# A change to a kernel

A Trainium2 kernel in raw Bass. Each change is traced through the code before it is run; then its result is given, and at the end why.

## The inputs

From the reference program:

~~~python
kernel_name = 'mk_gnn_ffn_d2_gnn_r16_ad7b88'
~~~

The reference program's inputs, by name, type and shape:

~~~text
x: float32 [6250, 256]
src: int32 [100000]
dst: int32 [100000]
edge_weight: float32 [100000]
L0_gnn_W: float32 [256, 256]
L0_gnn_bias: float32 [256]
L0_gnn_gamma: float32 [256]
L0_gnn_beta: float32 [256]
L0_ffn_attention_mask: float32 [8, 1, 1, 256]
L0_ffn_wr: float32 [256, 1]
L0_ffn_br: float32 [1]
L0_ffn_w1: float32 [256, 1024]
L0_ffn_b1: float32 [1024]
L0_ffn_w2: float32 [1024, 256]
L0_ffn_b2: float32 [256]
L1_gnn_W1: float32 [256, 256]
L1_gnn_b1: float32 [256]
L1_gnn_W2: float32 [256, 256]
L1_gnn_b2: float32 [256]
L1_gnn_eps: float32 [1]
L1_gnn_offset: float32 [256]
L1_gnn_scale: float32 [256]
L1_ffn_Wr: float32 [256, 8]
L1_ffn_br: float32 [8]
L1_ffn_ln_g: float32 [8, 256]
L1_ffn_ln_b: float32 [8, 256]
L1_ffn_W1: float32 [8, 256, 1024]
L1_ffn_b1: float32 [8, 1024]
L1_ffn_W2: float32 [8, 1024, 256]
L1_ffn_b2: float32 [8, 256]
~~~

## The kernel

This version passes the check below. Parts that the changes do not touch are left out, as marked.

~~~python
from contextlib import ExitStack, contextmanager
import concourse.bass as bass
from concourse import mybir
ALU = mybir.AluOpType
ACT = mybir.ActivationFunctionType
AX = mybir.AxisListType
F32 = mybir.dt.float32
I32 = mybir.dt.int32
U32 = mybir.dt.uint32
F32R = mybir.dt.float32r
BF16 = mybir.dt.bfloat16
P = 128
# ... lines 13 to 18 left out
EP = 125
EJ = E // EP
GC = 20
NG = EJ // GC
EG = 5
RUN = 8
TP, TB = 50, 25
RUNS_D = -(-(GC * EP + NT * (RUN - 1)) // (RUN * P))
SLOT_C = RUNS_D * RUN
BIG = 8192
CHUNKS = -(-(E + NT * (RUN - 1)) // P)
SLOTS = CHUNKS + NT - 1
TRASH = P * CHUNKS
RECORDS = TRASH + RUNS_D * P * RUN
# ... lines 33 to 41 left out
NE = 8
# ... lines 43 to 50 left out
assert EP * EJ == E and NG * GC == EJ and RUNS_D * RUN * P < BIG and CHUNKS % GSEM == 0 and SLOTS % GB == 0 and RING % GSEM == 0 and NT % GROUP == 0 and GROUPS % 2 == 1
LN_EPS = 1e-5
assert E + NT * (RUN - 1) <= NT * GB * P and CHUNKS <= NT * GB and NT - 1 < RING
assert STEPS - 1 >= NT and GB * (STEPS - 1) >= (GB + 1) * (NT - 1)
assert RUN == 8 and P == 128 and RUNS_D <= 4 and NG <= P and NG % EG == 0 and NT <= TP == 2 * TB
class Steps:
    def __init__(self, engine, sem):
        self.engine, self.sem, self.base, self.n = engine, sem, 0, 0
# ... lines 59 to 73 left out
def build(nc, x, src, dst, edge_weight, g0_w, g0_bias, g0_gamma, g0_beta, f0_wr_in, f0_br, f0_w1, f0_b1_in, f0_w2, f0_b2_in,
          g1_w1, g1_b1, g1_w2, g1_b2, g1_eps, g1_offset, g1_scale, m_wr, m_br, m_g, m_b, m_w1, m_b1, m_w2, m_b2, out):
    dram = lambda name, shape, dt=F32: nc.dram_tensor(name, shape, dt, kind="Internal").ap()
# ... lines 77 to 87 left out
    with ctx:
        def sem(name):
            return ctx.enter_context(nc.semaphore(name))
        def sb(name, shape, dt=F32, at=None):
            return (at or ctx).enter_context(nc.sbuf_tensor(name, shape, dt))
        s = Steps(nc.vector, sem("vector_step"))
        dma_open = sem("indirect_dma_open")
        psum = ctx.enter_context(nc.psum_tensor("psum", [P, 8, BANK], F32))
        X = sb("X", [P, NT + 1, D])
        ident = sb("ident", [P, P])
        columns = sb("columns", [P, P])
        before = sb("before", [P, P])
# ... lines 100 to 145 left out
            steps(dve.scalar_tensor_tensor(spread, spread, 0.25, spread, ALU.mult, ALU.mult))
            steps(dve.tensor_tensor(var, of[:, :, 2], of[:, :, 5], ALU.add))
            steps(dve.scalar_tensor_tensor(var, var, 1.0 / D, spread, ALU.mult, ALU.add))
        def row_moments(dve, steps):
            moments_of(dve, steps, slice(0, NT))
        var_ready, root_ready = sem("var_ready"), sem("root_ready")
        def row_rstd(dve, steps, eps, n):
            dve.tensor_scalar(rstd[:], moments[:, :, 1], eps, None, ALU.add).then_inc(var_ready, 1)
            dve.wait_ge(root_ready, n)
            steps(dve.reciprocal(rstd[:], rstd[:]))
        def row_root(act, n):
            act.wait_ge(var_ready, n)
            act.activation(rstd[:], rstd[:], ACT.Sqrt).then_inc(root_ready, 1)
        def normalise_tile(dve, to, rows, t):
            return dve.tensor_scalar(to, row(rows, t), moments[:, bass.ds(t, 1), 0], rstd[:, bass.ds(t, 1)],
                                     ALU.subtract, ALU.mult)
# ... lines 162 to 167 stand in the diff
            chunk_hot = at_early("chunk_hot", [P, 2, SLOTS], F32, 4 * SLOTS)
            rows = at_early("rows", [P, 7, 2 * P], F32, 6 * SLOTS)
            field_ints = at_early("field_ints", [P, 2, 4 * P], I32, 6 * SLOTS + 14 * P)
            src_i = here("src_i", [P, EJ], I32)
            dst_i = here("dst_i", [P, EJ], I32)
            fields = here("fields", [P, 2, EJ])
            code, w_e = fields[:, 0, :], fields[:, 1, :]
            tile_b = here("tile_b", [P, EJ], BF16)
            tile_i = code.bitcast(I32)
            hot = here("hot", [P, TP, EJ], BF16)
            base = here("base", [P, EJ])
            unit = here("unit", [P, 2 * TP], BF16)
            total_t, before_t, offset_t = (here(w, [P, NG]) for w in ("total_t", "before_t", "offset_t"))
            ranker, ranker_f = here("ranker", [P, P], BF16), here("ranker_f", [P, P])
            off_edges = here("off_edges", [P, 1])
            total = here("total", [P, TP])
# ... lines 184 to 187 left out
            tile_size, size_of_rank, end_of_rank, first_of_rank = (here(w, [P, TP]) for w in ("tile_size", "size_of_rank", "end_of_rank", "first_of_rank"))
# ... lines 189 to 195 left out
            slot_rank, slot_tile_f, ring_no, slot_lo, slot_hi, slot_row = (slot_columns[:, f, :] for f in range(6))
            chunk_of_slot = here("chunk_of_slot", [P, SLOT_COLUMNS])
            slot_rows = here("slot_rows", [3 * SLOT_COLUMNS, P], I32)
            shift = here("shift", [P, NT + 1])
            edges = here("edges", [P, 2 * (NT + 1)])
            spread = here("spread", [P, EG, 2 * (NT + 1)])
            slot_no = here("slot_no", [P, SLOT_COLUMNS])
            run_no = here("run_no", [P, RUNS_D])
            over = here("over", [P, EJ])
            passed = over[:, 0:SLOT_COLUMNS * NT].rearrange("p (k t) -> p k t", t=NT)
            passed_of = over[:, SLOT_COLUMNS * NT:2 * SLOT_COLUMNS * NT].rearrange("p (k t) -> p k t", t=NT)
            ring_start = here("ring_start", [P, CHUNKS // RING])
            moved = here("moved", [P, EG, RUNS_D])
            place = here("place", [P, NG, RUNS_D], I32)
            slot_i, row_i, high_i, column_i = (here(w, [P, 2, GC], I32) for w in ("slot_i", "row_i", "high_i", "column_i"))
            to_row = here("to_row", [P, 2, GC, P])
# ... lines 212 to 218 stand in the diff
            minus_mean = here("minus_mean", [P, NT])
            small_i = value[:].rearrange("p u j f c -> p (u j f c)").bitcast(I32)[:, 0:2 * P]
            in_column = value[:].rearrange("p u j f c -> p (u j f c)")[:, 2 * P:2 * P + EJ]
            upto = over[:]
            zero = to_row[:].rearrange("p u j q -> p (u j q)")
            words = 2 * RECORDS // P
            by_row = records.rearrange("(r f) -> r f", f=2)
            src_in, rest_in = sem("src_in"), sem("dst_and_weight_in")
            x_loaded = sem("x_loaded")
            pads_set = sem("pads_set")
            iota_done = sem("iota_done")
            zero_set = sem("zero_set")
            records_clear = sem("records_clear")
            consts_done, hot_done = sem("consts_done"), sem("hot_done")
            counts_made, counts_kept = sem("counts_made"), sem("counts_kept")
            COLUMN_TOTALS, GROUP_TOTALS, SUMS_OVER_GROUPS, RUNS_TURNED, RANKED_TILES, FIRSTS = 1, 2, 4, 5, 7, 8
            TILES_KEPT, GROUPS_KEPT, RUNS_KNOWN = 1, 2, 3
            hi_kept, lo_kept, bases_moved = sem("base_hi_kept"), sem("base_lo_kept"), sem("bases_moved")
            map_ready, map_turned, map_kept = sem("map_ready"), sem("map_turned"), sem("map_kept")
            map_moved, map_in, bounds_spread = sem("map_moved"), sem("map_in"), sem("slot_bounds_spread")
            tiles_ordered = sem("tiles_ordered")
            RANKS_KNOWN, FIRSTS_KNOWN = 1, 2
            spread_ready, edges_spread, placed = sem("spread_ready"), sem("edges_spread"), sem("placed")
            ranked, slots_read = sem("ranked"), sem("slots_read")
            to_row_ready = sem("to_row_ready")
            permuted, across_kept, turned, rec_kept = (sem(w) for w in ("permuted", "across_kept", "records_turned", "rec_kept"))
# ... lines 245 to 251 stand in the diff
            def column_counts(h):
                return psum[0:TP, h, 0:HALF]
            def chunk_groups(k):
# ... lines 255 to 260 stand in the diff
            def tiles_in(g):
                first = max(0, g - XN_FROM) * XN_PER
                return range(first, min(NT, first + XN_PER)) if g >= XN_FROM else range(0)
            @block.sync
            def _(sp):
                sp.dma_start(src_i[0:EP, :], src.rearrange("(p j) -> p j", j=EJ)).then_inc(src_in, 16)
                sp.dma_start(dst_i[0:EP, :], dst.rearrange("(p j) -> p j", j=EJ)).then_inc(rest_in, 16)
                sp.dma_start(w_e[0:EP], edge_weight.rearrange("(p j) -> p j", j=EJ)).then_inc(rest_in, 16)
                sp.wait_ge(pads_set, 1)
                sp.dma_start(X[:, 0:NT - 1, :], by_node(x)).then_inc(x_loaded, 16)
                sp.dma_start(X[0:NLAST, NT - 1, :], x[(NT - 1) * P:N, :]).then_inc(x_loaded, 16)
                sp.wait_ge(zero_set, 1)
                sp.dma_start(records.rearrange("(q c) -> q c", q=P), zero[:, 0:words]).then_inc(records_clear, 16)
                sp.wait_ge(hi_kept, 1)
                sp.dma_start(hot[EP:EP + 1, :, :], base_hi[0:TP, :]).then_inc(bases_moved, 16)
                sp.wait_ge(lo_kept, 1)
                sp.dma_start(hot[EP + 1:EP + 2, :, :], base_lo[0:TP, :]).then_inc(bases_moved, 16)
                for t in range(NT):
                    sp.wait_ge(xn_ready, t + 1)
                    sp.dma_start(table[0][t * P:(t + 1) * P, :], xn[:, t % 4, :]).then_inc(stored[t % 4], 16)
                sp.wait_ge(map_kept, 1)
# ... lines 282 to 288 left out
                for u in range(2):
                    sp.wait_ge(scattered[u], 16 * RUNS_D * (NG // 2))
                for u in range(4):
                    sp.wait_ge(stored[u], 16 * (NT // 4 + (u < NT % 4)))
                sp.wait_ge(map_in, 64)
            @block.gpsimd
            def _(pool):
                pool.memset(zero, 0.0).then_inc(zero_set, 1)
                pool.iota(small_i[:, 0:P], [[1, P]], base=0, channel_multiplier=0).then_inc(iota_done, 1)
                pool.iota(small_i[:, P:P + 1], [[0, 1]], base=0, channel_multiplier=1).then_inc(iota_done, 1)
                pool.iota(small_i[:, P + 8:P + 8 + SLOT_COLUMNS], [[P, SLOT_COLUMNS]], base=0, channel_multiplier=1).then_inc(iota_done, 1)
                pool.iota(small_i[:, P + 16:P + 16 + RUNS_D], [[P, RUNS_D]], base=0, channel_multiplier=1).then_inc(iota_done, 1)
                pool.wait_ge(records_clear, 16)
                def scatter(g):
                    if g % EG == 0:
                        pool.wait_ge(placed, g // EG + 1)
                    pool.wait_ge(rec_kept, g + 1)
                    if g >= 1:
                        pool.wait_ge(scattered[(g - 1) % 2], 16 * RUNS_D * ((g - 1) // 2 + 1))
                    pool.sem_inc(dma_open, 1)
# ... lines 309 to 315 stand in the diff
            def _(dve):
                dve.memset(X[:, NT - 1:NT + 1, :], 0.0).then_inc(pads_set, 1)
                dve.wait_ge(iota_done, 4)
                s(dve.tensor_copy(columns[:], small_i[:, 0:P]))
                s(dve.tensor_copy(part[:], small_i[:, P:P + 1]))
                s(dve.memset(unit[:], 0.0))
                s(dve.memset(unit[:, TP:TP + 1], 1.0))
                s(dve.memset(hot[0:EP, NT:TP, :], 0.0))
                s(dve.tensor_copy(slot_no[:], small_i[:, P + 8:P + 8 + SLOT_COLUMNS]))
                s(dve.tensor_copy(run_no[:], small_i[:, P + 16:P + 16 + RUNS_D]))
                s(dve.tensor_scalar(ident[:], columns[:], part[:, 0:1], None, ALU.is_equal))
                s(dve.tensor_scalar(before[:], columns[:], part[:, 0:1], None, ALU.is_gt))
                s(dve.memset(ones[:], 1.0))
                s(dve.tensor_scalar(last_nodes[:], part[:], float(NLAST), None, ALU.is_lt))
                dve.engine_nop().then_inc(consts_done, 1)
                s(dve.scalar_tensor_tensor(ranker_f[:], ident[:], float(BIG), before[:], ALU.mult, ALU.add))
                s(dve.tensor_scalar(off_edges[:], part[:], float(EP), None, ALU.is_ge))
# ... lines 333 to 339 left out
                s(dve.tensor_scalar(tile_i[0:EP, :], src_i[0:EP, :], 7, None, ALU.logical_shift_right))
                s(dve.tensor_copy(tile_b[0:EP, :], tile_i[0:EP, :]))
                for t in range(NT):
                    dve.tensor_scalar(hot[0:EP, t, :], tile_b[0:EP, :], float(t), None, ALU.is_equal).then_inc(hot_done, 1)
                dve.wait_ge(rest_in, 32)
                s(dve.tensor_scalar(src_i[0:EP, :], src_i[0:EP, :], P - 1, None, ALU.bitwise_and))
                s(dve.scalar_tensor_tensor(code[0:EP, :], dst_i[0:EP, :], float(P), src_i[0:EP, :], ALU.mult, ALU.add))
                dve.wait_ge(counts_made, COLUMN_TOTALS)
                for h in range(2):
                    s(dve.tensor_tensor_scan(upto[0:TP, h * HALF:(h + 1) * HALF], ones[0:TP, 0:1].to_broadcast([TP, HALF]), column_counts(h), 0.0,
                                             ALU.mult, ALU.add))
                ends = upto[0:TP, GC - 1:EJ:GC].rearrange("p (h g) -> p h g", h=2)
# ... lines 352 to 362 left out
                s(dve.tensor_scalar(padded_i[0:NG, :], total[0:NG, 0:NT], float(RUN - 1), None, ALU.add))
# ... lines 364 to 367 left out
                dve.tensor_scalar(run_slot[0:NG, 0:NT], first_run[0:NG, :], float(RUN), None, ALU.mult).then_inc(counts_kept, 1)
# ... lines 369 to 371 left out
                by_group = [TP, NG, GC]
                s(dve.tensor_tensor(base[0:TP].rearrange("p (g j) -> p g j", j=GC), in_column[0:TP].rearrange("p (g j) -> p g j", j=GC),
                                    offset_t[0:TP, :].unsqueeze(2).to_broadcast(by_group), ALU.add))
                dve.tensor_copy(base_hi[0:TP], base[0:TP]).then_inc(hi_kept, 1)
                dve.wait_ge(hi_kept, 1)
                dve.tensor_tensor(base_lo[0:TP], base[0:TP], base_hi[0:TP], ALU.subtract).then_inc(lo_kept, 1)
                dve.wait_ge(counts_made, SUMS_OVER_GROUPS)
                s(dve.tensor_scalar(tile_size_wide[0:NT, :], psum[0:NT, 3, 64:64 + P], float(RUN - 1), None, ALU.add))
                s(dve.scalar_tensor_tensor(size_order[0:NT, :], psum[0:NT, 3, 0:NT], 64.0, columns[0:NT, 0:NT], ALU.mult, ALU.add))
                s(dve.scalar_tensor_tensor(own_order[0:NT, :], psum[0:NT, 3, 64:65], 64.0, part[0:NT, :], ALU.mult, ALU.add))
                s(dve.tensor_scalar(smaller[0:NT, :], size_order[0:NT, :], own_order[0:NT, 0:1], 0.0, ALU.is_lt, ALU.add,
                                    accum_out=rank[0:NT, :]))
                dve.tensor_scalar(rank_hot[0:NT, :], columns[0:NT, 0:NT], rank[0:NT, 0:1], None, ALU.is_equal).then_inc(tiles_ordered, 1)
                dve.wait_ge(tiles_ordered, RANKS_KNOWN)
                dve.wait_ge(counts_made, RANKED_TILES)
                s(dve.tensor_copy(size_of_rank[:, 0:NT], psum[:, 3, 192:192 + NT]))
                s(dve.tensor_copy(rank_tile_f[:, 0:NT], psum[:, 3, 256:256 + NT]))
                s(dve.tensor_tensor_scan(end_of_rank[:, 0:NT], ones[:, 0:NT], size_of_rank[:, 0:NT], 0.0, ALU.mult, ALU.add))
                s(dve.tensor_tensor(first_of_rank[:, 0:NT], end_of_rank[:, 0:NT], size_of_rank[:, 0:NT], ALU.subtract))
                s(dve.scalar_tensor_tensor(smaller[0:NT, :], rank_hot[0:NT, :], 1.0, first_of_rank[0:NT, 0:NT], ALU.mult, ALU.mult,
# ... lines 392 to 397 stand in the diff
                s(dve.tensor_tensor(edges[0:NG, NT + 2:2 * NT + 2], shift[0:NG, 1:NT + 1], shift[0:NG, 0:NT], ALU.subtract))
                def spread_edges(k):
                    n = chunk_groups(k)
                    dve.tensor_tensor(spread[0:NG, 0:n, :], edges[0:NG, :].unsqueeze(1).to_broadcast([NG, n, 2 * (NT + 1)]),
                                      ident[0:NG, EG * k:EG * k + n].unsqueeze(2).to_broadcast([NG, n, 2 * (NT + 1)]),
                                      ALU.mult).then_inc(spread_ready, 1)
                def place_runs(k):
                    n = chunk_groups(k)
                    dve.wait_ge(edges_spread, k + 1)
                    of = psum[:, 7, 0:n * 2 * (NT + 1)].rearrange("p (g e) -> p g e", g=n)
                    four = [P, n, RUNS_D, NT + 1]
                    reached = over[:, 0:n * RUNS_D * (NT + 1)].rearrange("p (g d t) -> p g d t", g=n, d=RUNS_D)
                    s(dve.tensor_tensor(reached, of[:, :, 0:NT + 1].unsqueeze(2).to_broadcast(four),
                                        run_no[:].unsqueeze(1).unsqueeze(3).to_broadcast(four), ALU.is_le))
                    s(dve.tensor_tensor(reached, reached, of[:, :, NT + 1:2 * (NT + 1)].unsqueeze(2).to_broadcast(four), ALU.mult))
                    s(dve.tensor_reduce(moved[:, 0:n, :], reached, AX.X, ALU.add))
                    dve.scalar_tensor_tensor(place[:, EG * k:EG * k + n, :], run_no[:].unsqueeze(1).to_broadcast([P, n, RUNS_D]), float(RUN),
# ... lines 415 to 417 left out
                def order_slots():
                    s(dve.tensor_copy(end_i[:], end_of_rank[:, 0:NT]))
                    s(dve.tensor_scalar(end_i[:], end_i[:], 7, None, ALU.logical_shift_right))
                    s(dve.tensor_tensor(last_slot[:], end_i[:], columns[:, 0:NT], ALU.add))
# ... lines 422 to 427 left out
                    s(dve.tensor_tensor(passed, slot_no[:].unsqueeze(2).to_broadcast(wide), last_slot[:].unsqueeze(1).to_broadcast(wide), ALU.is_gt))
                    s(dve.tensor_reduce(slot_rank, passed, AX.X, ALU.add))
                    for f in range(3):
                        s(dve.tensor_tensor(passed_of, passed, rise[:, f, :].unsqueeze(1).to_broadcast(wide), ALU.mult))
# ... lines 432 to 440 left out
                    s(dve.tensor_scalar(ring_start[:], columns[:, 1:1 + rings], float(RING), None, ALU.mult))
                    s(dve.tensor_tensor(past_ring, chunk_of_slot[:].unsqueeze(2).to_broadcast([P, SLOT_COLUMNS, rings]),
                                        ring_start[:].unsqueeze(1).to_broadcast([P, SLOT_COLUMNS, rings]), ALU.is_ge))
# ... lines 444 to 446 left out
                    for h in range(2):
# ... lines 448 to 451 left out
                        s(dve.scalar_tensor_tensor(in_slot[:, of], hi, part[:, 0:1], in_slot[:, of], ALU.is_gt, ALU.mult))
                        s(dve.tensor_scalar(chunk_hot[:, 0, of], first, part[:, 0:1], None, ALU.is_equal))
                        s(dve.tensor_scalar(chunk_hot[:, 1, of], first, float(P), part[:, 0:1], ALU.add, ALU.is_equal))
                def read_slots(g):
                    u = g % 2
                    dve.wait_ge(ranked, g + 1)
                    dve.tensor_reduce(slot_i[0:EP, u, :], psum[0:EP, 2 * u:2 * u + 2, 0:GC * TB].rearrange("p b (j t) -> p j b t", t=TB),
                                      AX.XY, ALU.max).then_inc(slots_read, 1)
                for g in range(NG):
                    u = g % 2
                    if u == 0:
                        read_slots(g)
                        read_slots(g + 1)
                        dve.wait_ge(slots_read, g + 2)
                        dve.tensor_scalar(row_i[0:EP], slot_i[0:EP], 3, P - 1, ALU.logical_shift_right, ALU.bitwise_and)
                        s(dve.tensor_scalar(high_i[0:EP], slot_i[0:EP], 7, 3 * RUN, ALU.logical_shift_right, ALU.bitwise_and))
# ... lines 468 to 474 stand in the diff
                                      to_column[0:EP, u, :, :].unsqueeze(1).to_broadcast([EP, 2, GC, SLOT_C]),
                                      fields[0:EP, :, g * GC:(g + 1) * GC].unsqueeze(3).to_broadcast([EP, 2, GC, SLOT_C]), ALU.mult)
                    for q in range(ROW_PIECES):
# ... lines 478 to 484 stand in the diff
                        spread_edges(g // EG + 1)
                    if g < MOMENTS_AT:
                        if g == 0:
                            dve.wait_ge(x_loaded, 32)
                        for t in range(g * STATS_PER, min(NT, (g + 1) * STATS_PER)):
                            ins = dve.bn_stats(row(stats, t), row(X, t))
                        if g == MOMENTS_AT - 1:
                            s(ins)
                    if g % EG == 2 and g // EG + 1 < NG // EG:
                        place_runs(g // EG + 1)
                    if g == MOMENTS_AT:
                        row_moments(dve, s)
                        dve.tensor_scalar(rstd[:], moments[:, :, 1], 1e-5, None, ALU.add).then_inc(var_ready, 1)
                    if g == MOMENTS_AT + 2:
                        dve.wait_ge(root_ready, 1)
                        s(dve.reciprocal(rstd[:], rstd[:]))
                        dve.scalar_tensor_tensor(minus_mean[:], moments[:, :, 0], -1.0, rstd[:], ALU.mult, ALU.mult).then_inc(scale_ready, 1)
                order_slots()
            @block.scalar
            def _(act):
                for g in range(NG):
# ... lines 506 to 515 stand in the diff
                        act.wait_ge(scale_ready, 1)
                    for t in tiles_in(g):
                        if t >= 4:
                            act.wait_ge(stored[t % 4], 16 * (t // 4))
                        act.activation(xn[:, t % 4, :], row(X, t), ACT.Identity, bias=minus_mean[:, t:t + 1],
                                       scale=rstd[:, t:t + 1]).then_inc(xn_ready, 1)
                act.wait_ge(map_turned, 1)
                act.copy(slot_rows[:], psum[0:3 * SLOT_COLUMNS, 7, 0:P]).then_inc(map_kept, 1)
            @block.tensor
            def _(pe):
                pe.wait_ge(consts_done, 1)
                for t in range(NT):
                    pe.wait_ge(hot_done, t + 1)
                    for h in range(2):
                        ins = pe.matmul(column_counts(h), unit[0:EP, TP - t:2 * TP - t], hot[0:EP, t, h * HALF:(h + 1) * HALF],
                                        start=t == 0, stop=t == NT - 1)
                ins.then_inc(counts_made, 1)
                pe.wait_ge(counts_kept, TILES_KEPT)
                pe.transpose(psum[0:NG, 2, 0:TP], total_t[0:TP, :], ident[0:TP, 0:TP]).then_inc(counts_made, 1)
# ... lines 535 to 538 left out
                pe.transpose(psum[0:TP, 2, P:P + NG], run_slot[0:NG, :], ident[0:NG, 0:NG]).then_inc(counts_made, 1)
                pe.wait_ge(tiles_ordered, RANKS_KNOWN)
                pe.matmul(psum[:, 3, 192:192 + NT], tile_size_wide[0:NT, :], rank_hot[0:NT, :], start=True, stop=True).then_inc(counts_made, 1)
                pe.matmul(psum[:, 3, 256:256 + NT], tile_wide[0:NT, :], rank_hot[0:NT, :], start=True, stop=True).then_inc(counts_made, 1)
                pe.wait_ge(tiles_ordered, FIRSTS_KNOWN)
                pe.matmul(psum[0:NG, 2, 64:64 + NT], before[0:NG, 0:NG], total[0:NG, 0:NT], start=True, stop=False)
                pe.matmul(psum[0:NG, 2, 64:64 + NT], ones[0:NT, 0:NG], first_wide[0:NT, :], start=False, stop=True).then_inc(counts_made, 1)
                def edges_of(k):
                    n = chunk_groups(k)
                    pe.wait_ge(spread_ready, k + 1)
                    if k >= 1:
                        pe.wait_ge(placed, k)
                    pe.matmul(psum[:, 7, 0:n * 2 * (NT + 1)], ones[0:NG, :], spread[0:NG, 0:n, :].rearrange("p g e -> p (g e)"),
                              start=True, stop=True).then_inc(edges_spread, 1)
                def rank(g):
                    if g >= 2:
                        pe.wait_ge(slots_read, g - 1)
                    for b in range(2):
                        ins = pe.matmul(psum[:, 2 * (g % 2) + b, 0:GC * TB].rearrange("p (j t) -> p t j", t=TB), ranker[0:EP + 2, :],
                                        hot[0:EP + 2, b * TB:(b + 1) * TB, g * GC:(g + 1) * GC], start=True, stop=True)
# ... lines 559 to 567 stand in the diff
                rank(1)
                for g in range(NG):
                    u = g % 2
                    if u == 0 and g + 2 < NG:
# ... lines 572 to 578 stand in the diff
                        ins = pe.matmul(sums_of(u), value[0:EP, u, j, :, :].rearrange("p f c -> p (f c)"), to_row[0:EP, u, j, :],
                                        start=j == 0, stop=j == GC - 1)
                    ins.then_inc(permuted, 1)
                    if g % EG == 0 and g // EG + 1 < NG // EG:
                        edges_of(g // EG + 1)
                    if g >= 1:
                        turn(g - 1)
                turn(NG - 1)
                pe.wait_ge(map_ready, 1)
                pe.transpose(psum[0:3 * SLOT_COLUMNS, 7, 0:P], slot_columns[:, 0:3, :].rearrange("p f k -> p (f k)"), ident[:]).then_inc(map_turned, 1)
                for h in range(2):
                    for f in range(3):
                        to = bounds_of(f, h)
                        for k in range(4 * h, min(SLOT_COLUMNS, 4 * h + 4)):
                            n = min(P, SLOTS - k * P)
                            ins = pe.matmul(to[:, (k - 4 * h) * P:(k - 4 * h) * P + n], slot_columns[:, 3 + f, k:k + 1].to_broadcast([P, P]),
                                            ident[:, 0:n], start=True, stop=True)
                    ins.then_inc(bounds_spread, 1)
        A = sb("A", [P, 2 * UNITS, D], at=graph)
        complete = sb("complete", [1, STEPS], at=graph)
        finished = sb("finished", [1, STEPS + 1], at=graph)
        finish_tile = sb("finish_tile", [1, STEPS], I32, at=graph)
        def edge_fields(scope, name):
            return (sb(name + "source", [P, CHUNKS], I32, at=scope), sb(name + "local", [P, SLOTS], at=scope), sb(name + "weight", [P, SLOTS], at=scope))
        HB = HM // P
        norm_scope = ctx.enter_context(ExitStack())
        later_fields = -(-nc.sbuf_base // 32) * 32
        later_field = lambda name, columns, dt, before: nc.alloc_sbuf_tensor_at("e1_" + name, [P, columns], dt, offset=later_fields + 4 * before)
        later = (later_field("source", CHUNKS, I32, 0), later_field("local", SLOTS, F32, CHUNKS), later_field("weight", SLOTS, F32, CHUNKS + SLOTS))
        first_here = lambda what, shape, dt=F32: sb("f0_" + what, shape, dt, norm_scope)
        f0_first = first_here("w1", [P, KD * HB * P])
        f0_first_lo = nc.alloc_sbuf_tensor_at("f0_w1_lo", [P, KD * HB * P], F32R, offset=nc.sbuf_base - 4 * KD * HB * P)
        node_stats = sb("node_stats", [P, KD, NT + 1, 6], at=norm_scope)
# ... lines 612 to 618 left out
        class EdgeFields:
            def __init__(self, here):
                self.code_i, self.local_i = field_ints[:, 0, :], field_ints[:, 1, :]
                self.rows_in = [sem("rows_in0"), sem("rows_in1")]
                self.turned, self.slots_turned = sem("fields_turned"), sem("slots_turned")
# ... lines 624 to 639 left out
            def turn(self, pe):
                for b in range(7):
# ... lines 642 to 644 left out
                    ins = pe.transpose(psum[:, b // 4, b % 4 * P:b % 4 * P + n], rows[0:n, b, 0:2 * P:2], ident[0:n, 0:n])
                    if b in (3, 6):
                        ins.then_inc(self.turned, 1)
# ... lines 648 to 656 left out
            def make(self, dve):
                code_i, local_i = self.code_i, self.local_i
                for h, (start, end) in enumerate(self.halves(CHUNKS)):
                    dve.wait_ge(self.turned, h + 1)
# ... lines 661 to 677 left out
        class FinishedTile:
            def __init__(self, here, name):
                self.rows = here("rows", [P, D])
                self.staged, self.turned = sem(name + "staged"), sem(name + "tile_turned")
            def stage(self, act, k, t):
                wait(act, self.turned, k)
                act.copy(self.rows[:], row(A, t)).then_inc(self.staged, 1)
            def turn(self, pe, k, bank_free, times):
                wait(pe, bank_free, times)
                pe.wait_ge(self.staged, k + 1)
                for i in range(KD):
                    ins = pe.transpose(psum[:, 7, i * P:(i + 1) * P], self.rows[:, i * P:(i + 1) * P], ident[:])
                ins.then_inc(self.turned, 1)
        class NodeRows:
            def __init__(self, here):
# ... lines 693 to 696 left out
                self.xt_out, self.across, self.across_out = (sem("g0_" + w) for w in ("xt_out", "across", "across_out"))
# ... lines 698 to 702 left out
            def keep_turned(self, act, k):
                act.wait_ge(self.tile.turned, k + 1)
                act.copy(self.xt[:].rearrange("p k n -> p (k n)"), psum[:, 7, 0:D]).then_inc(self.xt_out, 1)
            def first_product(self, pe, k):
# ... lines 707 to 712 left out
                ins.then_inc(self.across, 1)
            def count(self, dve, k, t):
                dve.wait_ge(self.across, k + 1)
# ... lines 716 to 723 left out
            def keep_across(self, act, k, t):
                act.wait_ge(self.counted, k + 1)
                act.sem_inc(dma_open, 1)
                act.copy(row(A, t), psum[:, 7, D:2 * D]).then_inc(self.across_out, 1)
        class GraphTiles:
# ... lines 729 to 765 left out
            def keep_turned(self, act, k):
                act.wait_ge(self.tile.turned, k + 1)
                act.copy(self.xt[:].rearrange("p k n -> p (k n)"), psum[:, 7, 0:D]).then_inc(self.xt_out, 1)
# ... lines 769 to 844 left out
            def turn_normal(self, pe, k):
                pe.wait_ge(self.normal_ready, k + 1)
                wait(pe, self.normal_out, k)
                for i in range(KD):
                    ins = pe.transpose(psum[:, self.BANK_OF, i * P:(i + 1) * P], self.normal[:, i * P:(i + 1) * P], ident[:])
                ins.then_inc(self.normal_turned, 1)
            def keep_normal_turned(self, act, k):
                act.wait_ge(self.normal_turned, k + 1)
                wait(act, self.scored, k)
                act.copy(self.normal_t[:], psum[:, self.BANK_OF, 0:D]).then_inc(self.normal_out, 1)
# ... lines 855 to 875 left out
        def aggregate(rows, name, through_mlp, source, local, weight):
# ... lines 877 to 879 left out
            with ExitStack() as scope, nc.Block() as block:
                here = lambda what, shape, dt=F32: sb(name + what, shape, dt, scope)
# ... lines 882 to 941 left out
                def _(dve):
                    def make_routes(n, g):
                        for j in range(g * GSEM, (g + 1) * GSEM):
                            ins = dve.tensor_scalar(route[:, (n * GB + j) % (GB + GSEM), :], columns[:], local[:, n * GB + j:n * GB + j + 1],
                                                    weight[:, n * GB + j:n * GB + j + 1], ALU.is_equal, ALU.mult)
# ... lines 947 to 1002 left out
                def _(pe):
# ... lines 1004 to 1008 left out
                    for n in range(STEPS):
                        u = n % 2
                        for g in range(GROUPS_OF):
# ... lines 1012 to 1016 left out
                            _, at = nc.values_load_multi_w_load_instructions(
                                slot_ring[0:1, first:first + GSEM], engines=(mybir.EngineType.PE,), min_val=0, max_val=RING - 1,
                                skip_runtime_bounds_check_because="the ring's places are below its size")
                            for j in range(g * GSEM, (g + 1) * GSEM):
# ... lines 1021 to 1023 left out
                                ins = pe.matmul(sums_of(c), route[:, c % (GB + GSEM), :], row(got, at[j % GSEM]), start=True, stop=True)
# ... lines 1025 to 1104 left out
        assert f0_w1.shape[1] == HM
        token_scope = ctx.enter_context(ExitStack())
        with nc.Block() as block:
            here = lambda what, shape, dt=F32: sb("f0_" + what, shape, dt, token_scope)
# ... lines 1109 to 1137 left out
            normal, turned, kept = sem("ln1_normal"), sem("ln1_turned"), sem("ln1_kept")
# ... lines 1139 to 1160 left out
            class TopK:
                PRODUCTS = 12
                def __init__(self):
                    of = lambda what, shape, dt=F32: here("topk_" + what, shape, dt)
# ... lines 1165 to 1180 left out
                def search(self, dve, s):
# ... lines 1182 to 1193 left out
                    def find(keys, T, at):
                        wide = [P, DIGITS, NT]
                        for d in range(4):
                            unit = float(16 ** (3 - d))
                            s(dve.tensor_scalar(cand[:], columns[:, 1:1 + DIGITS], unit, T[:, 0:1], ALU.mult, ALU.add))
                            s(dve.tensor_tensor(self.reached[:], keys[:].unsqueeze(1).to_broadcast(wide),
                                                cand[:].unsqueeze(2).to_broadcast(wide), ALU.is_ge))
                            dve.tensor_reduce(hits[:], self.reached[:], AX.X, ALU.add).then_inc(counted, 1)
                            dve.wait_ge(counted_all, at + d + 1)
# ... lines 1203 to 1210 left out
                    s(dve.tensor_scalar(equal[:], hi[:], self.T_hi[:, 0:1], None, ALU.is_equal))
# ... lines 1212 to 1214 left out
                    s(dve.tensor_scalar(equal[:], lo[:], self.T_lo[:, 0:1], None, ALU.is_equal))
# ... lines 1216 to 1244 left out
            def _(pe):
                def turn_back(p):
                    pe.wait_ge(active, KD * (1 + -(-p // PER_STEP)))
                    wait(pe, summed, p - 1)
                    for j, t in enumerate(tiles_in(p)):
                        for k in range(KD):
                            ins = pe.transpose(psum[:, BACK[p % 2], j * D + k * P:j * D + (k + 1) * P], A[:, t, k * P:(k + 1) * P], ident[:])
                    ins.then_inc(back, 1)
                def turn(p):
                    pe.wait_ge(normal, tiles_in(p).stop)
                    wait(pe, kept, p)
                    for j in range(len(tiles_in(p))):
                        for k in range(KD):
                            ins = pe.transpose(psum[:, FORTH, j * D + k * P:j * D + (k + 1) * P], normal_of(p)[:, j, k * P:(k + 1) * P], ident[:])
                    ins.then_inc(turned, 1)
# ... lines 1260 to 1317 left out
            def _(act):
# ... lines 1319 to 1326 left out
                def keep_turned(p):
                    act.wait_ge(turned, p + 1)
                    act.copy(pair_of(A, p), psum[:, FORTH, 0:len(tiles_in(p)) * D].rearrange("p (j d) -> p j d", d=D)).then_inc(kept, 1)
                def round_x(m):
                    act.wait_ge(kept, m + 1)
                    wait(act, hid, HB * (m - 1))
                    act.copy(by_tile(xt_hi[:, m % 2, :, :]), unit_of(m)).then_inc(x_hi_ready, 1)
                def hidden(n, m):
                    wait(act, made, 2 * (m - 1))
                    for q in range(4):
# ... lines 1337 to 1344 left out
                        act.copy(ht_hi[:, m % 2, of], ht[:, of]).then_inc(h_hi, 1)
# ... lines 1346 to 1355 left out
                def keep_made(m):
                    act.wait_ge(x_ready, m + 1)
                    for j in range(2):
                        scale_rows(m, j)
                        act.wait_ge(made, 2 * m + (j + 1))
                        act.copy(A[:, 2 * m + j, :], psum[:, MADE + j, 0:D]).then_inc(made_out, 1)
                        for i in turns_behind(m, j):
                            keep_turned(i)
                act.copy(w1_hi[:], w1[:]).then_inc(high, 1)
# ... lines 1365 to 1374 left out
                act.copy(w2_hi[:], w2[:]).then_inc(high, 1)
                act.copy(b2_hi[:], b2[:]).then_inc(high, 1)
                act.copy(ones_r[:], ones[0:2, :]).then_inc(high, 1)
# ... lines 1378 to 1403 left out
            def _(dve):
# ... lines 1405 to 1446 left out
                def normalise(p):
                    wait(dve, turned, p - 1)
# ... lines 1449 to 1512 left out
        sb("later_fields", [P, -(-(later_fields - nc.sbuf_base) // 4) + CHUNKS + 2 * SLOTS], at=field_scope)
# ... lines 1514 to 1520 left out
        with ExitStack() as scope, nc.Block() as block:
            here = lambda what, shape, dt=F32: sb("e_" + what, shape, dt, scope)
            def loaded_and_low(what, shape):
                loaded = here(what, shape)
                offset = nc.sbuf_base - 4 * shape[1] * shape[2]
                return loaded, nc.alloc_sbuf_tensor_at("e_" + what + "_lo", shape, F32R, offset=offset)
# ... lines 1527 to 1541 left out
            def early(what, shape, dt=F32):
                size = 2 if dt is BF16 else 4
                for n in shape[1:]:
                    size *= n
                at, routing_at[0] = routing_at[0], routing_at[0] + (size + 31) // 32 * 32
                assert routing_at[0] <= inner_end
                return nc.alloc_sbuf_tensor_at("r_" + what, shape, dt, offset=at)
            C = 2 * NT
# ... lines 1550 to 1558 left out
            at = early("at", [P, C, NE])
# ... lines 1560 to 1578 left out
            turned, x_ready = sem("e_turned"), sem("e_x_ready")
# ... lines 1580 to 1585 left out
            def rounds(engine, start, work, loop=None):
                def at(n, u, left):
# ... lines 1588 to 1593 left out
                for n in range(start, 2):
                    work(at(n, n % 2, 4))
                with (loop or engine.Fori)(1, pairs + (PEELED - 2)) as i:
                    for u in range(2):
                        work(at(2 * i + u, u, 4))
                for r in range(4):
                    work(at(2 * pairs + (2 * PEELED - 4 + r), r % 2, 4 - r))
# ... lines 1601 to 1635 left out
            def _(pool):
# ... lines 1637 to 1661 left out
                pool.tensor_copy(columns_b[:], columns[:]).then_inc(prepared, 1)
# ... lines 1663 to 1669 left out
                wide = lambda of: of[:].unsqueeze(2).to_broadcast([P, NT, NE])
# ... lines 1671 to 1681 left out
            def _(pe):
                def work(part):
                    if part(2):
# ... lines 1685 to 1687 left out
                        for k in range(KD):
                            for j in range(2):
                                ins = pe.transpose(psum[:, 7 * u, k * MT + j * P:k * MT + (j + 1) * P],
                                                   rows[:, u, j, k * P:(k + 1) * P], ident[:])
                        ins.then_inc(turned, 1)
# ... lines 1693 to 1727 left out
                pe.matmul(psum[0:1, 7, 0:P], exp_f[:], ident[:], start=True, stop=True).then_inc(ranked, 1)
# ... lines 1729 to 1744 left out
            def _(dve):
# ... lines 1746 to 1748 left out
                def work(part):
# ... lines 1750 to 1763 left out
                    if part(2):
# ... lines 1765 to 1768 left out
                        dve.wait_ge(turned, m + 1)
                        wait(dve, hid, HB * (m - 1))
                        wait(dve, x_ready, m)
                        dve.tensor_copy(share_of[:, bass.ds(2 * m, 2)].unsqueeze(2), rows[:, u, :, D:D + NE][:, :, one])
# ... lines 1773 to 1792 left out
                numbers = columns[:, 0:NE].unsqueeze(1).to_broadcast([P, NT, NE])
                wide = lambda a: a.unsqueeze(2).to_broadcast([P, NT, NE])
                s(dve.tensor_tensor(logit[:], scores[:, 0:NT, :], router_bias[:].unsqueeze(1).to_broadcast([P, NT, NE]), ALU.add))
                def best(k, scores):
                    s(dve.tensor_reduce(top[:, :, k], scores[:], AX.X, ALU.max))
                    s(dve.tensor_tensor(picked[:], scores[:], wide(top[:, :, k]), ALU.is_equal))
                    s(dve.scalar_tensor_tensor(picked[:], picked[:], -float(NE), numbers, ALU.mult, ALU.add))
                    s(dve.tensor_reduce(pick[:], picked[:], AX.X, ALU.min))
                    s(dve.tensor_scalar(pick[:], pick[:], float(NE), None, ALU.add))
                    s(dve.tensor_tensor(hot[:, :, k, :], numbers, wide(pick[:]), ALU.is_equal))
# ... lines 1803 to 1826 left out
                for h in range(2):
                    s(dve.tensor_tensor(at[:, h * NT:(h + 1) * NT, :], psum[:, 1 + h, 0:NT * NE].rearrange("p (c e) -> p c e", e=NE),
                                        upto[:, :, h * NT:(h + 1) * NT].rearrange("p e c -> p c e"), ALU.add))
                s(dve.tensor_tensor(at[:], at[:], hot[:].rearrange("p t k e -> p (t k) e"), ALU.mult))
                s(dve.tensor_reduce(slot_f[:], at[:], AX.X, ALU.add))
# ... lines 1832 to 1834 left out
                def high_hots(g, u):
                    for c in range(2 * GROUP):
                        ins = dve.tensor_scalar(is_hi[:, u, c, :], columns_b[:, 0:SC], slot_hi[:, bass.ds(g * (2 * GROUP) + c, 1)], None, ALU.is_equal)
                    ins.then_inc(is_hi_ready, 1)
                def hots(g, u, again):
# ... lines 1840 to 1842 left out
                    for c in range(2 * GROUP):
                        ins = dve.tensor_scalar(is_lo[:, u, c, :], columns_b[:], slot_lo[:, bass.ds(g * (2 * GROUP) + c, 1)], None, ALU.is_equal)
# ... lines 1845 to 1863 left out
                for j in range(2):
                    half = lambda of: of.rearrange("p (c j) -> p c j", j=2)[:, :, j]
                    s(dve.tensor_scalar(half(pad[:]), half(psum[:, 5, 0:SC]), 0.0, past_end[:, j:j + 1], ALU.is_equal, ALU.mult))
# ... lines 1867 to 1871 left out
            def _(act):
# ... lines 1873 to 1876 left out
                def work(part):
                    if part(1):
# ... lines 1879 to 1881 left out
                        for q in range(4):
# ... lines 1883 to 1889 left out
                            act.copy(ht_hi[:, u, of], ht[:, of]).then_inc(h_hi, 1)
                    if part(2):
# ... lines 1892 to 1894 left out
                        act.copy(w1_hi[:, u, :], w1[:, u, :]).then_inc(w1_hi_ready, 1)
# ... lines 1896 to 1898 left out
                    if part(1):
# ... lines 1900 to 1902 left out
                        act.copy(w2_hi[:, u, :], w2[:, u, :]).then_inc(w2_hi_ready, 1)
# ... lines 1904 to 1920 left out
def kernel(x, src, dst, edge_weight, L0_gnn_W, L0_gnn_bias, L0_gnn_gamma, L0_gnn_beta, L0_ffn_attention_mask, L0_ffn_wr,
# ... lines 1922 to 1929 left out
    def weight_blocks(a):
        a = np.asarray(a)
        return a.reshape(NE, -1, P, a.shape[2]).transpose(0, 2, 1, 3)
# ... lines 1933 to 1944 left out
    args = {name: nc.dram_tensor("in_" + name, a.shape, mybir.dt.from_np(a.dtype), kind="ExternalInput").ap()
# ... lines 1946 to 1950 left out
~~~

## The check

Each version is built for the chip and then run in the instruction-level simulator with its race detector on. The run must end, and the outputs must be finite and agree with the reference within bounds. A version can fail by a data race, a semaphore race, a deadlock, NaN or inf, wrong values, a read of memory that it has not written, or a refusal by the build. The simulator fills memory that was never written with NaN and refuses most reads of bytes that still belong to an earlier tile.

## Change 1, to the kernel above

~~~diff
--- before.py
+++ after.py
@@ -162,6 +162,7 @@
         graph = ctx.enter_context(ExitStack())
         with ExitStack() as scope, nc.Block() as block:
             here = lambda name, shape, dt=F32: sb(name, shape, dt, scope)
+            ROW_PIECES, RECS, STATS_PER, XN_FROM, XN_PER = 4, 4, 3, 19, 3
             early = -(-(nc.sbuf_base + 18 * 4 * D) // 32) * 32
             at_early = lambda name, shape, dt, before: nc.alloc_sbuf_tensor_at(name, shape, dt, offset=early + 4 * before)
             in_slot = at_early("in_slot", [P, SLOTS], F32, 3 * SLOTS)
@@ -212,7 +213,8 @@
             to_column = here("to_column", [P, 2, GC, SLOT_C], BF16)
             value = here("value", [P, 2, GC, 2, SLOT_C])
             across = here("across", [2 * SLOT_C, 2, P])
-            rec = here("rec", [P, 2, RUNS_D, RUN, 2])
+            rec = here("rec", [P, RECS, RUNS_D, RUN, 2])
+            numbers = psum[:, 4, 0:P]
             xn = here("xn", [P, 4, D])
             tile_size_wide, tile_wide = xn[:, 0, 0:P], xn[:, 0, P:2 * P]
             size_order, rank_hot, smaller, first_wide = (xn[:, 1, 64 * i:64 * i + NT] for i in range(4))
@@ -245,7 +247,6 @@
             scattered = [sem("scattered0"), sem("scattered1")]
             scale_ready, xn_ready = sem("x_scale_ready"), sem("xn_ready")
             stored = [sem(f"xn_stored{u}") for u in range(4)]
-            ROW_PIECES, STATS_PER, XN_FROM, XN_PER = 4, 3, 19, 3
             MOMENTS_AT = -(-NT // STATS_PER)
             HALF = EJ // 2
             assert HALF <= BANK and HALF % GC == 0
@@ -255,6 +256,8 @@
                 return min(EG, NG - EG * k)
             def sums_of(u):
                 return psum[0:2 * SLOT_C, 5 + u, 0:P]
+            def turned_of(u):
+                return psum[:, 5 + u, P:P + 2 * SLOT_C]
             def bounds_of(f, h):
                 bank, at = (((0, 0), (1, 0)), ((2, 0), (3, 0)), ((5, 0), (6, 0)))[f][h]
                 return psum[:, bank, at:at + min(BANK, SLOTS - h * BANK)]
@@ -309,7 +312,7 @@
                     for d in range(RUNS_D):
                         pool.indirect_dma_start(
                             by_row, bass.IndirectOffsetOnAxis(ap=place[:, g, d:d + 1].bitcast(U32), axis=0),
-                            rec[:, g % 2, d, :, :].rearrange("p i f -> p (i f)"), None).then_inc(scattered[g % 2], 16)
+                            rec[:, g % RECS, d, :, :].rearrange("p i f -> p (i f)"), None).then_inc(scattered[g % 2], 16)
                 for g in range(NG):
                     scatter(g)
             @block.vector
@@ -392,6 +395,7 @@
                                            accum_out=tile_first[0:NT, :]))
                 dve.tensor_scalar(first_wide[0:NT, :], ident[0:NT, 0:NT], tile_first[0:NT, 0:1], None, ALU.mult).then_inc(tiles_ordered, 1)
                 dve.wait_ge(counts_made, FIRSTS)
+                s(dve.tensor_copy(numbers, columns[:]))
                 s(dve.tensor_tensor(shift[0:NG, 0:NT], psum[0:NG, 2, 64:64 + NT], run_slot[0:NG, 0:NT], ALU.subtract))
                 s(dve.tensor_copy(edges[0:NG, 1:NT + 1], upto_run[0:NG, :]))
                 s(dve.tensor_copy(edges[0:NG, NT + 1:NT + 2], shift[0:NG, 0:1]))
@@ -468,7 +472,7 @@
                         s(dve.scalar_tensor_tensor(column_i[0:EP], slot_i[0:EP], RUN - 1, high_i[0:EP], ALU.bitwise_and, ALU.bitwise_or))
                         s(dve.tensor_tensor(to_column[0:EP].rearrange("p u j c -> p (u j) c"),
                                             column_i[0:EP].rearrange("p u j -> p (u j)").unsqueeze(2).to_broadcast([EP, 2 * GC, SLOT_C]),
-                                            columns[0:EP, 0:SLOT_C].unsqueeze(1).to_broadcast([EP, 2 * GC, SLOT_C]), ALU.is_equal))
+                                            numbers[0:EP, 0:SLOT_C].unsqueeze(1).to_broadcast([EP, 2 * GC, SLOT_C]), ALU.is_equal))
                     if g >= 2:
                         dve.wait_ge(permuted, g - 1)
                     dve.tensor_tensor(value[0:EP, u, :, :, :].rearrange("p j f c -> p f j c"),
@@ -478,7 +482,7 @@
                         of = slice(q * GC // ROW_PIECES, (q + 1) * GC // ROW_PIECES)
                         shape = [EP, GC // ROW_PIECES, P]
                         dve.tensor_tensor(to_row[0:EP, u, of, :], row_i[0:EP, u, of].unsqueeze(2).to_broadcast(shape),
-                                          columns[0:EP, :].unsqueeze(1).to_broadcast(shape), ALU.is_equal).then_inc(to_row_ready, 1)
+                                          numbers[0:EP].unsqueeze(1).to_broadcast(shape), ALU.is_equal).then_inc(to_row_ready, 1)
                     if g == 0:
                         place_runs(0)
                     if g % EG == 0 and g // EG + 1 < NG // EG:
@@ -506,10 +510,10 @@
                     act.wait_ge(permuted, g + 1)
                     act.copy(across[:, g % 2, :], sums_of(g % 2)).then_inc(across_kept, 1)
                     act.wait_ge(turned, g + 1)
-                    if g >= 2:
-                        act.wait_ge(scattered[g % 2], 16 * RUNS_D * (g // 2))
-                    act.copy(rec[:, g % 2, :, :, :].rearrange("p d i f -> p f (d i)"),
-                             psum[:, 4, 0:2 * SLOT_C].rearrange("p (f c) -> p f c", f=2)).then_inc(rec_kept, 1)
+                    if g >= RECS:
+                        act.wait_ge(scattered[g % 2], 16 * RUNS_D * ((g - RECS) // 2 + 1))
+                    act.copy(rec[:, g % RECS, :, :, :].rearrange("p d i f -> p f (d i)"),
+                             turned_of(g % 2).rearrange("p (f c) -> p f c", f=2)).then_inc(rec_kept, 1)
                     if g == MOMENTS_AT:
                         row_root(act, 1)
                     if g == XN_FROM:
@@ -559,9 +563,7 @@
                     ins.then_inc(ranked, 1)
                 def turn(g):
                     pe.wait_ge(across_kept, g + 1)
-                    if g >= 1:
-                        pe.wait_ge(rec_kept, g)
-                    pe.transpose(psum[:, 4, 0:2 * SLOT_C], across[:, g % 2, :], ident[0:2 * SLOT_C, 0:2 * SLOT_C]).then_inc(turned, 1)
+                    pe.transpose(turned_of(g % 2), across[:, g % 2, :], ident[0:2 * SLOT_C, 0:2 * SLOT_C]).then_inc(turned, 1)
                 pe.wait_ge(bases_moved, 32)
                 rank(0)
                 edges_of(0)
@@ -572,7 +574,7 @@
                         rank(g + 2)
                         rank(g + 3)
                     if g >= 2:
-                        pe.wait_ge(across_kept, g - 1)
+                        pe.wait_ge(rec_kept, g - 1)
                     for j in range(GC):
                         if j % (GC // ROW_PIECES) == 0:
                             pe.wait_ge(to_row_ready, ROW_PIECES * g + j * ROW_PIECES // GC + 1)
~~~

### Trace

1. Hunks in order.
 - The constants move up and gain `RECS` = 4.
 - `rec` grows from 2 to `RECS` slots; `numbers = psum[:, 4, 0:P]` is new.
 - The old constants line goes.
 - `turned_of(u)` = bank 5+u, columns 128 to 128+2*SLOT_C.
 - Pool scatters from `rec[:, g % RECS, ...]`.
 - DVE copies `columns` into `numbers`.
 - `to_column` and `to_row` compare against `numbers`.
 - ACT waits on `scattered` from g = 4 on, reads `turned_of(g % 2)` and writes `rec[g % 4]`.
 - `turn` drops its `rec_kept` wait and writes `turned_of`.
 - PE's wait before `sums_of` changes from `across_kept` to `rec_kept`.

2. Names and space. `ROW_PIECES` and the others are bound before use. The later `numbers = columns[:, 0:NE]...` is local to another engine function. `rec` adds 2*RUNS_D*16*4 = 128*RUNS_D bytes, at most 512. The `at_early` tensors take an offset fixed before any `here` tensor, and `rec` comes after the large `hot`, so their addresses do not move. The full sum cannot be formed, and the growth is small.

3. Are the new operands legal? `dve.tensor_copy(numbers, columns[:])` writes fp32 into PSUM, a 4-byte write. Each comparison has one SBUF input (`row_i` or `column_i`) and one PSUM input. The Trainium skill's PSUM page permits one PSUM tensor input per VectorE instruction. Broadcasts to [EP, 5, 128] and [EP, 2*GC, SLOT_C] match the shapes.

4. Who else touches bank 4? `rank` uses banks 0 to 3, `edges_of` bank 7, sums 5 and 6, and `bounds_of` 0, 1, 2, 3, 5, 6. The old transposes have left bank 4. The copy is wrapped in `s(...)` and precedes every comparison on DVE. Matmuls in the left-out lines near 535 cannot be checked; those printed around them use banks 2 and 3. `numbers` is filled on all 128 partitions, so reading 0:EP finds written data.

5. Slots of `rec`. At g = 4 ACT waits for `scattered[0] >= 16 * RUNS_D * 1`, which is scatter 0. At g = 5, (1)//2+1 = 1 gives scatter 1. At g = 6, 2//2+1 = 2 gives scatters 0 and 2. At NG-1 it is scatter NG-5. Each time the slot's last reader is finished.

6. Can another scatter's increments meet that wait early? At g = 6 scatter 4 may be in flight on `scattered[0]`. Pool issues scatter g only after `scattered[(g - 1) % 2]` holds the full count of g-1, so scatter 4 starts after 3, which starts after 2. The threshold is crossed only by scatter 2's last increment. No semaphore race.

7. Banks 5 and 6 in the loop. PE order is sums(0), sums(1), turn(0), sums(2), turn(1), and so on. turn(0) waits for `across_kept >= 1`, so ACT has finished reading sums(0) in bank 5. sums(2) waits for `rec_kept >= 1`, so ACT has finished reading turned(0) in bank 5. At g = 20, `rec_kept >= 19` covers turned(18). While ACT reads sums(g) in bank 5 for an even trip, PE can fill bank 6. The transpose's flag clearing falls between two closed sum groups of one bank, so no partial sum is lost.

8. Does `across` still hold? ACT rewrites `across[:, g % 2]` at trip g, after waiting for `turned >= g - 1` at trip g-2. Its reader turn(g-2) is done.

9. Does the new wait close a cycle? sums(g) needs ACT's trip g-2, which needs turn(g-2), issued in PE's trip g-1, and scatter g-6. Scatter 0 needs `placed >= 1`, from DVE's trip 0, and `edges_of(0)` precedes PE's loop. At g = 5k `edges_of(k+1)` needs `placed >= k + 1`, made at DVE's trip 5(k-1)+2. `value` at trip g needs only sums(g-2). No cycle.

10. The end of the loop. NG is even, since the DVE trips pair `g` with `g + 1`, so the last trip has u = 1 and turn(NG-1) now writes bank 6, columns from 128. ACT reads it in the copy that gives `rec_kept` = NG. What does PE do after turn(NG-1)? It runs `pe.wait_ge(map_ready, 1)`, the transpose into bank 7, then the `bounds_of` matmuls. `bounds_of(2, 0)` is bank 5 and `bounds_of(2, 1)` is bank 6, from column 0.

11. Is bank 5 safe there? turn(NG-1) waited for `across_kept >= NG`. ACT's queue is strict FIFO, and its copy of turned(NG-2) comes before the `across` copy of NG-1. Bank 5 is closed.

12. Is bank 6 safe? The last `rec_kept` wait on PE is at g = NG-1, with value NG-2, covering turned(NG-3). None follows. `across_kept >= NG` precedes the transpose, so it says nothing of the later read. The printed PE tail is complete, and its only other wait is `map_ready`.

13. Could `map_ready` carry ACT's progress? DVE produces it in `order_slots`. The printed DVE waits in the loop are `ranked`, `slots_read`, `permuted`, `edges_spread`, `x_loaded` and `root_ready`; `root_ready` comes from trip `MOMENTS_AT` of ACT. None follows ACT's last copy. The line that increments `map_ready` is left out, but the printed slot computations need nothing from `rec`. ACT waits for `map_turned` only after its loop, and PE never waits for `map_kept`.

14. Do the accesses overlap? ACT's last copy reads bank 6 columns 128 to 128+2*SLOT_C on 128 partitions. PE writes all 128 partitions of bank 6 in blocks of up to P columns. The k = 5 block, if present, hits those very columns, and the k = 4 block already shares the bank and its quadrants. The skill's PSUM page calls a TensorE write with a ScalarE read of one bank × quadrant a collision. ACT can be late too, since it first waits for scatter NG-5. The old code read bank 4 here, which no bound used.

15. The operands, slot counts, semaphore thresholds and loop handovers close. The remaining fault is the unordered pair in bank 6 at the tail: ACT's read of turned(NG-1) against PE's `bounds_of(2, 1)`. DVE's long slot ordering may separate them in time, yet no printed wait does. The forecast is a data race report, with some doubt from the left-out `map_ready` lines.

Verdict before the run: it fails with a data race (chance of passing: 27 in 100).

### Result

The version failed with a data race.

~~~text
PsumBankConflict: PSUM bank conflict (core 0): PE WRITE(psum) and the earlier Activation READ(psum) both use PSUM bank 6, partitions 0-31, and nothing orders them: the earlier instruction is Activation instruction #130 and engine PE is only synchronized with Activation instructions through #129.
Prior Instruction I-1834 : ACT TensorCopy wait:S[scattered1]>=864 out=[dt.float32@rec_set+144:[[192, 128], [1, 2], [2, 24]]] in=[dt.float32@psum_set+3200:[[4096, 128], [1, 48]]]  update:S[rec_kept]++1
Current Instruction I-3240 :  PE Matmult out=[dt.float32@psum_set+3072:[[4096, 128], [1, 128]]] in=[dt.float32@ident_set:[[128, 128], [1, 128]], dt.float32@slot_columns_set+39:[[42, 128], [0, 128]]] start_tensor_calc=True stop_tensor_calc=True tile_size=(128, 128) tile_position=(0, 0) 
~~~

## Trying a fix

Steps 12 to 14 found this. The read is turned(NG-1) in bank 6 (3200 = 6*512 + 128), waiting for 864 on scattered1; the write at 3072 is bounds_of(2, 1), k = 4. The PE tail must wait for rec_kept at NG.

~~~diff
--- before.py
+++ after.py
@@ -588,4 +588,5 @@
                 turn(NG - 1)
                 pe.wait_ge(map_ready, 1)
+                pe.wait_ge(rec_kept, NG)
                 pe.transpose(psum[0:3 * SLOT_COLUMNS, 7, 0:P], slot_columns[:, 0:3, :].rearrange("p f k -> p (f k)"), ident[:]).then_inc(map_turned, 1)
                 for h in range(2):
~~~

The new wait orders the last turned_of copy, and every earlier one, before all bounds_of matmuls. ACT reaches that copy without anything from the PE tail: it waits for map_turned only after its loop, so no cycle arises. The semaphore rises once per trip, so its total is NG. No space is added. The remaining risk is a later fault that the early stop hid, such as another bank conflict in left-out lines. Chance of passing: 90 in 100.

The patched version passed the check.

The pass confirms that `pe.wait_ge(rec_kept, NG)` closes the reported pair without a deadlock; the patched version was not run on a chip. It cures the fault and keeps the whole change. It gives up some overlap: the map transpose and the bounds outside bank 6 now also wait for ACT's last copy. "The PE tail must wait" is too strong, since placing the bounds clear of bank 6 could also separate the pair.

## Why change 1 failed

The Trainium skill's PSUM page decides it: a TensorE write and a ScalarE read in one bank × quadrant at once collide, whichever columns they use. Before the change the turned records lay in bank 4, which no bound used, and `across_kept` covered ACT's last read of bank 6. A chip is exposed too, if the two meet in time; the k = 5 block also overwrites the columns being read.

The trace in hindsight. Step 12 decided it, and steps 13 and 14 completed it. Step 9 is false where it says "`value` at trip g needs only sums(g-2)": it also reads `to_column`, whose `slot_i` comes after `dve.wait_ge(ranked, g + 1)`. Its trip "5(k-1)+2" also fails for k = 0, where `place_runs(0)` in DVE's trip 0 makes the count. No cycle results, since `rank` is issued ahead of the sums and waits only for earlier slot reads, and the patched version ran to its end. Step 13 rested on the left-out `map_ready` line; the message settles that it carries nothing of ACT #130. Step 14's "if present" is settled too: a 42-wide `slot_columns` over six fields gives seven columns, so k = 5 exists. Step 4's left-out matmuls drew no report in either run.

To carry over. When a buffer moves into a PSUM bank that code after the loop reuses, check that the writer there is ordered after the last trip's read of the new buffer, directly or through other waits. A semaphore raised by an earlier copy of the same trip does not cover it.
